# A change to a kernel

A Trainium2 kernel in raw Bass. Each change is traced through the code before it is run; then its result is given, and at the end why.

## The kernel

This version passes the check below. Parts that the changes do not touch are left out, as marked.

~~~python
import itertools
import concourse.bass as bass
from concourse import mybir
from contextlib import ExitStack
F32 = mybir.dt.float32
F32R = mybir.dt.float32r
ALU = mybir.AluOpType
ACT = mybir.ActivationFunctionType
AX = mybir.AxisListType
P = 128
BATCH, SEQ, D = 4, 512, 256
TOKENS = BATCH * SEQ
TPB = SEQ // P
TILES = TOKENS // P
DC = D // P
CTX = 1601
CT = -(-CTX // P)
CLAST = CTX - (CT - 1) * P
# ... lines 19 to 24 stand in the diff
HEADS, QD = 8, 64
HALF = QD // 2
KEYS, TOPK, EXPERTS = 32, 4, 256
QC = HEADS * QD // P
FIRSTS = EXPERTS // KEYS
EVICTED = 2
ATT_SCALE = float(D) ** -0.5
class Stage:
    def __init__(self, nc, ctx, name, sems=None):
        self.nc, self.ctx, self.name, self.sems = nc, ctx, name, sems or ctx
    def sb(self, name, shape, dt=F32):
        return self.ctx.enter_context(self.nc.sbuf_tensor(f"{self.name}_{name}", shape, dt))
    def ps(self, name, shape, dt=F32):
        return self.ctx.enter_context(self.nc.psum_tensor(f"{self.name}_{name}", shape, dt))
    def sem(self, name):
        return self.sems.enter_context(self.nc.semaphore(f"{self.name}_{name}"))
def context_pieces(d, keep, b):
    par = b % 2
    th, tl, ch, cl, raw = (keep[n] for n in ("cTh", "cTl", "cNh", "cNl", "raw"))
    out = []
    for k in range(DC):
        for a in range(0, CTX, SEQ):
            e = min(a + SEQ, CTX)
            out.append((d["ctxT"][b, k * P:(k + 1) * P, a:e], lambda s, n=e - a: raw[:, s, 0:n],
                        th[par][:, k, a:e], tl[par][:, k, a:e]))
# ... lines 50 to 58 stand in the diff
        pe.matmul(out, lh, rh, start=(i == 0), stop=False)
        pe.matmul(out, lh, rl, start=False, stop=False)
        last = pe.matmul(out, ll, rh, start=False, stop=(i == n - 1))
    return last
def rstd_tail(dve, link, ve, root, y, t, u, rstd):
    link(dve.reciprocal(y, root))
# ... lines 65 to 67 left out
def stage_gru(nc, keep, d, ctx, sems):
    x_all, ident, mv2 = keep["x"], keep["ident"], keep["mv2"]
    Mh, Ml, WvTh, WvTl = keep["Mh"], keep["Ml"], keep["WvTh"], keep["WvTl"]
    q0h, q0l = keep["qT0"]
    st = Stage(nc, ctx, "gru", sems)
    LEFT = keep["moments_left"]
    ZB = 3
    w = st.sb("w", [P, 4, DC, D])
    wa = st.sb("wa", [P, 2, DC, D])
    wvT = st.sb("wvT", [P, DC, D])
    wh = st.sb("wh", [P, 4, DC, D], F32R)
    wl = st.sb("wl", [P, 4, DC, D], F32R)
    xTh = st.sb("xTh", [P, 2, DC, SEQ], F32R)
    xTl = st.sb("xTl", [P, 2, DC, SEQ], F32R)
    xn = st.sb("xn", [P, 2, TPB, D])
    wout = st.sb("wout", [P, 2 * DC, D])
# ... lines 84 to 89 left out
    bout = st.sb("bout", [P, D])
# ... lines 91 to 95 left out
    pT = keep["pR"][:, 0:DC]
    pP = keep["pQ"]
    pOs = [bank.rearrange("p (t d) -> p t d", d=D) for bank in (keep["pR"][:, DC], keep["pA"][:])]
    GATES = ("Wz_f", "Wh_f", "Wz_b", "Wh_b")
    ld_x0 = [st.sem(f"ld_x0{t}") for t in range(TPB)]
    ld_x = [st.sem(f"ld_x{b}") for b in range(BATCH)]
    ld_w = [st.sem(f"ld_{n}") for n in GATES]
    ld_wa, ld_wv, ld_bias, ld_bout, ld_wout = (
        st.sem(n) for n in ("ld_wa", "ld_wv", "ld_bias", "ld_bout", "ld_wout"))
    xn0_ready, x0T_mm, x0Th_ready, x0Tl_ready, mhalf_set = (
        st.sem(n) for n in ("xn0_ready", "x0T_mm", "x0Th_ready", "x0Tl_ready", "mhalf_set"))
    dve_chain, ident_set, ident_ready, table_set = (st.sem(n) for n in ("dve_chain", "ident_set", "ident_ready", "table_set"))
    ve_ready, root_ready, nbias_ready = st.sem("ve_ready"), st.sem("root_ready"), st.sem("nbias_ready")
    half_ready, offset1_ready, offset_ready = st.sem("half_ready"), st.sem("offset1_ready"), st.sem("offset_ready")
    wh_ready, wl_pool, wl_dve = st.sem("wh_ready"), st.sem("wl_pool"), st.sem("wl_dve")
    prep_mm, prep_hi, prep_lo = st.sem("prep_mm"), st.sem("prep_hi"), st.sem("prep_lo")
    xn_ready, xT_mm, xTh_ready, xTl_ready = (st.sem(n) for n in ("xn_ready", "xT_mm", "xTh_ready", "xTl_ready"))
    proj_mm, gates, g_ready, zg_ready, h_ready = (
        st.sem(n) for n in ("proj_mm", "gates", "g_ready", "zg_ready", "h_ready"))
    ve2_ready, q0_mm, q0_high, q0_low = (st.sem(n) for n in ("ve2_ready", "q0_mm", "q0_high", "q0_low"))
    xb_ready, out_mm, x2_ready = st.sem("xb_ready"), st.sem("out_mm"), st.sem("x2_ready")
    ld_piece = [st.sem(f"ld_piece{n}") for n in range(RAW)]
    piece_hi, piece_lo, pad_set = st.sem("piece_hi"), st.sem("piece_lo"), st.sem("pad_set")
    pieces = context_pieces(d, keep, 0)
    keep["gru"] = {"gates": gates, "g_ready": g_ready, "h_ready": h_ready, "xb_ready": xb_ready, "out_mm": out_mm,
                   "x2_ready": x2_ready, "q0_low": q0_low, "piece_lo": piece_lo, "pad_set": pad_set,
                   "offset_ready": offset_ready, "rstd": rstd, "offset": offset, "hT": hT, "wout": wout, "pO": pOs}
    FIRST = 6
    LATE = BATCH * 2 * DC - 2
    LASTU = BATCH * 2 * DC - 1
    UNITS = 2 * DC
    DENSE = 13
    HALVED = (2 * UNITS - 1, 2 * UNITS + 2, LASTU - 2)
    def pieces_at(n):
        left = BATCH * UNITS - FIRST
        return range(PIECES * (n - FIRST) // left, PIECES * (n + 1 - FIRST) // left) if n >= FIRST else range(0)
    def sync(sp):
        def x_tile(eng, t):
            eng.dma_start(x_all[:, t], d["x"][0, t * P:(t + 1) * P, :]).then_inc(ld_x0[t], 16)
        def gate(eng, m):
            eng.dma_start(w[:, m], d[GATES[m]].rearrange("(k p) n -> p k n", p=P)).then_inc(ld_w[m], 16)
        x_tile(sp, 0)
        x_tile(sp, 2)
        gate(sp, 1)
        for b in range(1, BATCH):
            sp.dma_start(x_all[:, b * TPB:(b + 1) * TPB, :],
                         d["x"][b].rearrange("(t p) d -> p t d", p=P)).then_inc(ld_x[b], 16)
            if b == 1:
                gate(sp, 3)
        for m, n in enumerate(("xWq", "xWk")):
            sp.dma_start(wa[:, m], d[n].rearrange("(k p) n -> p k n", p=P)).then_inc(ld_wa, 16)
        sp.dma_start(wvT[:], d["xWvT"].rearrange("(k p) n -> p k n", p=P)).then_inc(ld_wv, 16)
        sp.dma_start(wout[:], d["W_out"].rearrange("(k p) n -> p k n", p=P)).then_inc(ld_wout, 16)
# ... lines 149 to 154 stand in the diff
        pool.wait_ge(ident_set, 1)
        pool.affine_select(out=ident[:], in_=ident[:], compare_op=ALU.not_equal, fill=1.0, base=0,
                           pattern=[[-1, P]], channel_multiplier=1).then_inc(ident_ready, 1)
        pool.memset(mhalf[:], -0.5).then_inc(mhalf_set, 1)
        pool.wait_ge(mhalf_set, 1)
        def inverse_roots(ready, a, e):
            if ready <= BATCH:
                pool.wait_ge(ve_ready, ready)
            pool.tensor_tensor(rstd[:, a:e], ve[:, a:e], mhalf[:].broadcast_to([P, e - a]), ALU.pow)\
# ... lines 164 to 166 left out
        for m in (1, 3):
            if m == 3:
                inverse_roots(2, TPB, 2 * TPB)
                pool.wait_ge(root_ready, 2)
                pool.tensor_tensor(offset[:, TPB:2 * TPB], nmean[:, TPB:2 * TPB], rstd[:, TPB:2 * TPB], ALU.mult)\
                    .then_inc(offset1_ready, 1)
            pool.wait_ge(wh_ready, m + 1)
# ... lines 174 to 186 stand in the diff
                return range(1, TPB) if u == UNITS - 1 else range(0)
            return range(u, u + 1)
        for b in range(BATCH):
            for u in range(UNITS):
                n = b * UNITS + u
                if n < LATE:
                    piece_lows([n])
                pool.wait_ge(gates, 3 * n + 1)
                pool.wait_ge(g_ready, n + 1)
# ... lines 196 to 209 left out
                for t in biased(b, u):
                    xb = x_all[:, b * TPB + t]
                    pool.tensor_tensor(xb, xb, bout[:], ALU.add).then_inc(xb_ready, 1)
        piece_lows(range(LATE, BATCH * UNITS))
    def scalar(act):
# ... lines 215 to 222 left out
        def weight_high(m):
            act.wait_ge(ld_w[m], 16)
            act.activation(wh[:, m], w[:, m], ACT.Copy).then_inc(wh_ready, 1)
        def high(b):
# ... lines 227 to 229 left out
            for k in range(DC):
                last = act.activation(xTh[:, b % 2, k], pT[:, k], ACT.Copy)
            last.then_inc(xTh_ready, 1)
        def normalise(b, tiles):
# ... lines 234 to 241 left out
            for t in tiles:
                i = b % BATCH * TPB + t
                last = act.activation(xn[:, b % 2, t], x_all[:, i], ACT.Identity, scale=rstd[:, i:i + 1],
# ... lines 245 to 248 left out
        for k in range(DC):
            act.wait_ge(x0T_mm, k + 1)
            act.activation(xTh[:, 0, k], pT[:, k], ACT.Copy).then_inc(x0Th_ready, 1)
        for m in range(1, 4):
            weight_high(m)
        act.wait_ge(ld_bias, 16)
        act.wait_ge(nbias_ready, 1)
        for b in range(BATCH):
# ... lines 257 to 264 stand in the diff
                act.wait_ge(proj_mm, 2 * n + 1)
                if n >= ZB:
                    act.wait_ge(h_ready, n - ZB + 1)
                zp = pP[:, (2 * n) % 4]
                act.activation(z[:, n % ZB], zp, ACT.Sigmoid,
                               bias=bias[:, 2 * way, ch:ch + 1]).then_inc(gates, 1)
                act.activation(c[:, n % ZB], zp, ACT.Sigmoid, scale=-1.0,
                               bias=nbias[:, 2 * way, ch:ch + 1]).then_inc(gates, 1)
                if n == 2:
                    high(1)
                if n == LASTU:
                    for k in range(DC):
                        act.wait_ge(q0_mm, k + 1)
                        act.activation(q0h[:, k], pT[:, k], ACT.Copy).then_inc(q0_high, 1)
                act.wait_ge(proj_mm, 2 * n + 2)
                if n >= 2:
                    act.wait_ge(g_ready, n - 1)
                act.activation(sg[:, u % 2], pP[:, (2 * n + 1) % 4], ACT.Sigmoid,
                               bias=bias[:, 2 * way + 1, ch:ch + 1]).then_inc(gates, 1)
# ... lines 284 to 291 left out
                if n == UNITS - 2:
                    act.wait_ge(prep_mm, 1)
                    act.activation(Mh[:], pOs[0], ACT.Copy).then_inc(prep_hi, 1)
                if n == UNITS:
                    act.wait_ge(ld_wv, 16)
                    act.activation(WvTh[:], wvT[:], ACT.Copy).then_inc(prep_hi, 1)
    def vector(dve):
# ... lines 299 to 310 left out
        def low(b):
# ... lines 312 to 314 left out
            for k in range(DC):
                last = dve.tensor_tensor(xTl[:, b % 2, k], pT[:, k], xTh[:, b % 2, k].bitcast(F32),
                                         ALU.subtract)
            last.then_inc(xTl_ready, 1)
        def weight_low(m):
            dve.wait_ge(wh_ready, m + 1)
            dve.tensor_tensor(wl[:, m], w[:, m], wh[:, m].bitcast(F32), ALU.subtract).then_inc(wl_dve, 1)
# ... lines 322 to 340 left out
        for t in range(TPB):
            dve.tensor_scalar(xn[:, 0, t], x_all[:, t], mv1[:, t, 0:1], rstd[:, t:t + 1],
                              ALU.subtract, ALU.mult).then_inc(xn0_ready, 1)
        weight_low(0)
        for k in range(DC):
            dve.wait_ge(x0Th_ready, k + 1)
            dve.tensor_tensor(xTl[:, 0, k], pT[:, k], xTh[:, 0, k].bitcast(F32), ALU.subtract)\
# ... lines 348 to 353 left out
        def candidate(n):
            u, way, ch = n % UNITS, n % UNITS // DC, n % DC
            dve.wait_ge(gates, 3 * n + 3)
# ... lines 357 to 359 left out
            dve.scalar_tensor_tensor(out=g[:, u % 2], in0=hp, scalar=bias_half[:, 2 * way + 1, ch:ch + 1],
                                     in1=sg[:, u % 2], op0=ALU.add, op1=ALU.max).then_inc(g_ready, 1)
        dve.wait_ge(half_ready, 1)
        candidate(0)
        def scan(b, u):
            n = b * UNITS + u
            dve.wait_ge(zg_ready, n + 1)
            dve.wait_ge(gates, 3 * n + 2)
            if b >= 2 and u == 0:
                dve.wait_ge(out_mm, TPB * (b - 1))
# ... lines 370 to 372 left out
            dve.tensor_tensor_scan(hT[:, b % 2, u], keepg, add, 0.0, ALU.mult, ALU.add).then_inc(h_ready, 1)
        def residual(b, half):
            dve.wait_ge(xb_ready, TPB * b + 2 * half + 2)
            dve.wait_ge(out_mm, TPB * b + 2 * half + 2)
            xb = x_all[:, b * TPB + 2 * half:b * TPB + 2 * half + 2, :]
            dve.tensor_tensor(xb, pOs[half], xb, ALU.add).then_inc(x2_ready, 1)
# ... lines 379 to 384 left out
        for b in range(BATCH):
            for u in range(UNITS):
# ... lines 387 to 389 left out
                if n == LASTU:
                    residual(BATCH - 2, 0)
                    for k in range(DC):
                        dve.wait_ge(q0_high, k + 1)
                        dve.tensor_tensor(q0l[:, k], pT[:, k], q0h[:, k].bitcast(F32), ALU.subtract).then_inc(q0_low, 1)
# ... lines 395 to 403 left out
                if n == UNITS - 1:
                    dve.wait_ge(prep_hi, 1)
                    dve.tensor_tensor(Ml[:], pOs[0], Mh[:].bitcast(F32), ALU.subtract).then_inc(prep_lo, 1)
                if n == UNITS + 1:
                    variances(3)
                if n == UNITS + 2:
                    dve.wait_ge(prep_hi, 2)
                    dve.tensor_tensor(WvTl[:], wvT[:], WvTh[:].bitcast(F32), ALU.subtract).then_inc(prep_lo, 1)
# ... lines 412 to 418 left out
    def tensor(pe):
# ... lines 420 to 457 left out
        def output(b, t):
            if t == 0:
                pe.wait_ge(h_ready, UNITS * (b + 1))
# ... lines 461 to 468 left out
            last.then_inc(out_mm, 1)
# ... lines 470 to 475 left out
        def dense(count):
            for _ in range(count):
                pe.matmul(pP[:, 3, 0:P], ident[:], ident[:], start=True, stop=True)
# ... lines 479 to 482 left out
        for b in range(BATCH):
            if b >= 1:
                pe.wait_ge(xTl_ready, b)
            for j in range(2 * UNITS):
                n = 2 * UNITS * b + j
                way, ch, m = j // (2 * DC), (j // 2) % DC, j % 2
                if n >= 4:
                    if m == 0:
                        pe.wait_ge(gates, 3 * ((n - 4) // 2) + 2)
                    else:
                        pe.wait_ge(gates, 3 * ((n - 4) // 2) + 3)
                        pe.wait_ge(g_ready, (n - 4) // 2 + 1)
                if n == 0:
                    first_projection()
                    continue
                cols = slice(ch * P, (ch + 1) * P)
                if n in (1, 2 * DC, 2 * DC + 1):
# ... lines 500 to 512 left out
                    continue
# ... lines 514 to 523 left out
def stage_attention(nc, keep, d, ctx, sems):
    x_all, ident, mv2, mv3 = keep["x"], keep["ident"], keep["mv2"], keep["mv3"]
    Mh, Ml, WvTh, WvTl = keep["Mh"], keep["Ml"], keep["WvTh"], keep["WvTl"]
    cTh, cTl, cNh, cNl = keep["cTh"], keep["cTl"], keep["cNh"], keep["cNl"]
# ... lines 528 to 531 left out
    RING = 3
    GROUPS = [range(i, min(i + 4, CT)) for i in range(0, CT, 4)]
    NG = len(GROUPS)
# ... lines 535 to 537 left out
    def at_tile(g):
        out = []
        for word in (ODD if g % 2 else EVEN).split():
            kind, _, back = word.partition("-")
            a = g - int(back or 0)
            if 0 <= a < TILES:
                out.append((kind[0], a, int(kind[1:] or 0)))
# ... lines 545 to 573 left out
        return [it for j in range(KB) for it in between_scores(g, j)]
    SLOTS = [at_tile(g) for g in range(TILES + 3)]
    ring = [it for slot in SLOTS for it in slot if it[0] in "XQPO"]
    place = {it: n for n, it in enumerate(ring)}
    halved = {it: n for n, it in enumerate([it for it in ring if it[0] != "O"])}
    st = Stage(nc, ctx, "att", sems)
# ... lines 580 to 586 stand in the diff
    part = st.sb("part", [P, 2, 2])
    rowsum = st.sb("rowsum", [P, 2])
    rinv = st.sb("rinv", [P, TPB])
    stats = st.sb("stats", [P, TILES, 6])
# ... lines 591 to 597 stand in the diff
    gru = keep["gru"]
    LASTB, UNITS = BATCH - 1, 2 * DC
    dve_chain, xn_ready = st.sem("dve_chain"), st.sem("xn_ready")
    root_ready, ve_ready, root3_ready, ve3_ready = (
        st.sem(n) for n in ("root_ready", "ve_ready", "root3_ready", "ve3_ready"))
    ld_piece = [st.sem(f"ld_piece{n}") for n in range(RAW)]
    piece_hi, piece_lo, pad_set = st.sem("piece_hi"), st.sem("piece_lo"), st.sem("pad_set")
# ... lines 605 to 610 stand in the diff
                   "ld_key": ld_key, "bank_free": bank_free, "last_x": place[("X", BATCH + 1, DC - 1)] + 1}
    pieces = [p for b in range(1, BATCH) for p in context_pieces(d, keep, b)]
    for k in range(DC):
        pieces.append((d["fWq"][k * P:(k + 1) * P, :], lambda s: keep["raw"][:, s], keep["wqh"][:, k], keep["wql"][:, k]))
    def pieces_at(g):
        b, q = g // TPB, -(-PIECES // TPB)
        if b + 1 >= BATCH:
            n = PIECES * (BATCH - 1) + g - TPB * (BATCH - 1)
            return range(n, min(n + 1, len(pieces)))
        return range(b * PIECES + min(q * (g % TPB), PIECES), b * PIECES + min(q * (g % TPB + 1), PIECES))
    def wait_recurrence(eng):
        eng.wait_ge(gru["out_mm"], TILES)
        eng.wait_ge(gru["h_ready"], BATCH * UNITS)
        eng.wait_ge(gru["xb_ready"], TILES)
    def wait_context(eng, i):
        if i == 0:
            wait_recurrence(eng)
        b, n = i // PIECES + 1, i % PIECES
        if b == BATCH:
            eng.wait_ge(score_mm, KB * TPB * (BATCH - 1))
        if 2 <= b < BATCH:
            if n < DC * -(-CTX // SEQ):
                eng.wait_ge(score_mm, KB * TPB * (b - 1))
            else:
                eng.wait_ge(value_mm, NG * TPB * (b - 1))
    def half(it, which, n):
        kind, a, i = it
        bank = pR[:, n % RING]
        if kind == "X":
# ... lines 640 to 650 stand in the diff
            eng.wait_ge(score_mm, KB * TPB * (BATCH - 1))
        elif kind == "X" and a >= 2:
            eng.wait_ge(bank_full, place[("Q", a - 1, DC - 1)] + 1)
        elif kind == "Q" and a >= 2:
            eng.wait_ge(score_mm, KB * TPB * (a - 1))
        elif kind == "P" and a >= 2:
            eng.wait_ge(value_mm, NG * (a // 2 * 2 - 1) + i + 1)
    def sync(sp):
        sp.wait_ge(gru["piece_lo"], PIECES)
# ... lines 660 to 665 stand in the diff
        sp.dma_start(keep["down"][:], d["downT"].rearrange("(k p) n -> p k n", p=P)).then_inc(ld_key, 16)
        sp.wait_ge(zeroed, 1)
        for h in range(2):
            q = 2 * h * HALF
            sp.dma_start(key[q:q + KEYS - FIRSTS, q:q + HALF], d["keys"][0, FIRSTS:KEYS]).then_inc(ld_key, 16)
            sp.dma_start(key[q + KEYS - FIRSTS:q + KEYS, q:q + HALF], d["keys"][0, 0:FIRSTS]).then_inc(ld_key, 16)
            q += HALF
            sp.dma_start(key[q:q + HALF, q:q + HALF], d["keys"][1]).then_inc(ld_key, 16)
        sp.wait_ge(ld_key, 112)
    def gpsimd(pool):
        pool.memset(key[:], 0.0).then_inc(zeroed, 1)
        def roots(n, a, e):
            pool.wait_ge(ve_ready, n)
            pool.tensor_tensor(rstd[:, a:e], ve[:, a:e], mhalf[:].broadcast_to([P, e - a]), ALU.pow)\
                .then_inc(root_ready, 1)
        def new_roots(b):
            a, e = b * TPB, (b + 1) * TPB
            pool.wait_ge(ve3_ready, b + 1)
            pool.tensor_tensor(rstd3[:, a:e], ve3[:, a:e], mhalf[:].broadcast_to([P, TPB]), ALU.pow)\
                .then_inc(root3_ready, 1)
# ... lines 686 to 691 stand in the diff
            if g > TPB and g % TPB == 0:
                new_roots(g // TPB - 2)
            for i in pieces_at(g):
# ... lines 695 to 700 stand in the diff
        def high(it):
            n = place[it]
            act.wait_ge(bank_full, n + 1)
            wait_overwrite(act, it)
            to, bank = half(it, 0, n)
            act.activation(to, bank, ACT.Copy).then_inc(bank_high, 1)
        def values_high(p):
            act.wait_ge(value_mm, 2 * NG * (p + 1))
            if p >= 1:
# ... lines 710 to 718 stand in the diff
                act.wait_ge(ld_bq, 16)
                act.wait_ge(piece_lo, len(pieces))
            if j < EVICTED:
                act.wait_ge(query_mm, j + 1)
                act.activation(keep["raw"][:, j], pS[:, j], ACT.Identity, bias=bq[:, j:j + 1]).then_inc(query_read, 1)
        act.wait_ge(gru["offset_ready"], LASTB + 1)
        for t in range(TPB):
            i = TPB + t
            last = act.activation(xn[:, t], x_all[:, i], ACT.Identity, scale=gru["rstd"][:, i:i + 1],
                                  bias=gru["offset"][:, i:i + 1])
        last.then_inc(xn_ready, 1)
        for g in range(TILES + 3):
# ... lines 731 to 733 left out
            for it in SLOTS[g]:
                if it[0] == "E":
                    act.wait_ge(max_ready, g + 1)
                    if g >= 2:
                        act.wait_ge(bank_full, place[("P", g - 2, NG - 1)] + 1)
                        act.wait_ge(rinv_ready, g - 1)
                    full = (KB - 1) * WIDE
                    act.activation(prob[:, g % 2, 0:full].rearrange("p (b n) -> p b n", n=WIDE),
                                   pS[:, 0:KB - 1, 0:WIDE], ACT.Exp, bias=nmax[:, g % 2:g % 2 + 1],
                                   scale=ATT_SCALE, accum_out=part[:, g % 2, 0:1]).then_inc(exp_ready, 1)
                    act.activation(prob[:, g % 2, full:CTX], pS[:, KB - 1, 0:CTX - full], ACT.Exp,
                                   bias=nmax[:, g % 2:g % 2 + 1], scale=ATT_SCALE,
# ... lines 746 to 755 left out
    def vector(dve):
# ... lines 757 to 763 left out
        def normalise(b):
# ... lines 765 to 770 left out
            for t in range(TPB):
                i = (b % BATCH) * TPB + t
                mv, by = (mv2, rstd) if b < BATCH else (mv3, rstd3)
                last = dve.tensor_scalar(xn[:, t], x_all[:, i], mv[:, i, 0:1], by[:, i:i + 1],
                                         ALU.subtract, ALU.mult)
            last.then_inc(xn_ready, 1)
        def low(it):
# ... lines 778 to 783 stand in the diff
            n = place[("O", g, 0)]
            dve.wait_ge(bank_full, n + 1)
            dve.scalar_tensor_tensor(out=x_all[:, g], in0=pR[:, n % RING, 0:D], scalar=rinv[:, g % TPB:g % TPB + 1],
                                     in1=x_all[:, g], op0=ALU.mult, op1=ALU.add).then_inc(bank_free, 1)
        def values_low(p):
# ... lines 789 to 791 left out
            to, hi = (v[:].rearrange("p c n -> p (c n)") for v in (vT[1], vT[0]))
            dve.tensor_tensor(to, pA[:], hi.bitcast(F32), ALU.subtract).then_inc(value_low, 1)
        def new_moments(g):
            dve.wait_ge(bank_free, place[("O", g, 0)] + 1)
            link(dve.bn_stats(stats[:, g], x_all[:, g]))
            dve.bn_aggr(mv3[:, g], stats[:, g]).then_inc(x3_ready, 1)
        def row_max(g):
            h = g % 2
            for j in range(KB):
# ... lines 801 to 806 left out
                last = dve.tensor_reduce(mx[:, h, j:j + 1], pS[:, j, 0:min(SPANS[j][1], CTX) - SPANS[j][0]], AX.X,
# ... lines 808 to 812 left out
        def left_moments(b):
            dve.wait_ge(gru["x2_ready"], 2 * (b + 1))
# ... lines 815 to 821 left out
        def last_residual(half):
            a = LASTB * TPB + 2 * half
            dve.wait_ge(gru["out_mm"], a + 2)
            dve.wait_ge(gru["xb_ready"], a + 2)
            dve.tensor_tensor(x_all[:, a:a + 2], gru["pO"][half], x_all[:, a:a + 2], ALU.add)\
                .then_inc(gru["x2_ready"], 1)
        for g in range(TILES + 3):
# ... lines 829 to 834 stand in the diff
            if g < TILES:
                row_max(g)
            if g == 0:
                left_moments(2)
                last_residual(0)
                last_residual(1)
            for it in SLOTS[g]:
                if it in early(g):
                    continue
# ... lines 844 to 863 left out
    def tensor(pe):
        def wait_gates(j):
            if j == 0:
                pe.wait_ge(gru["q0_low"], DC)
                pe.wait_ge(gru["piece_lo"], DC * -(-CTX // SEQ))
                pe.wait_ge(gru["pad_set"], 2)
            n = (BATCH * UNITS - 2) + j // 2
            if j % 2 == 0:
                pe.wait_ge(gru["gates"], 3 * n + 2)
            else:
                pe.wait_ge(gru["gates"], 3 * n + 3)
                pe.wait_ge(gru["g_ready"], n + 1)
        def last_output(t):
            pe.wait_ge(gru["h_ready"], BATCH * UNITS)
            pe.wait_ge(gru["x2_ready"], 2 * LASTB - 1 + t // 2)
            for k in range(UNITS):
                last = pe.matmul(gru["pO"][t // 2][:, t % 2], gru["hT"][:, LASTB % 2, k, t * P:(t + 1) * P],
                                 gru["wout"][:, k], start=(k == 0), stop=(k == UNITS - 1))
            last.then_inc(gru["out_mm"], 1)
        def scores(g):
            b, t = g // TPB, g % TPB
            if b >= 1:
                pe.wait_ge(bank_free, place[("Q", b, DC - 1)] + 1)
            if b >= 1 and t == 0:
                pe.wait_ge(piece_lo, PIECES * b)
                pe.wait_ge(pad_set, 2)
# ... lines 890 to 902 left out
        def item(it):
            kind, a, i = it
            if kind in "AB":
                p, ch = a // 2, "AB".index(kind)
                if kind == "A":
                    pe.wait_ge(bank_free, place[("P", a + 1, i)] + 1)
                    if i == 0 and p >= 1:
                        pe.wait_ge(value_low, p)
                    if i == 0 and p == 0:
# ... lines 912 to 924 stand in the diff
                if i == 0:
                    pe.wait_ge(bank_free, place[("X", BATCH, DC - 1)] + 1)
                    pe.wait_ge(piece_lo, len(pieces))
                    pe.wait_ge(exp_ready, 2 * TILES)
                cols = slice(i * P, (i + 1) * P)
# ... lines 930 to 934 left out
            if n >= RING:
                pe.wait_ge(bank_free, n - RING + 1)
            if n == RING - 1:
                pe.wait_ge(gru["x2_ready"], 2 * BATCH - 1)
            bank = pR[:, n % RING]
            if kind == "X":
                pe.wait_ge(xn_ready, a)
                for t in range(TPB):
                    last = pe.transpose(bank[:, t * P:(t + 1) * P], xn[:, t, i * P:(i + 1) * P], ident[:])
            elif kind == "Q":
                pe.wait_ge(bank_free, place[("X", a, DC - 1)] + 1)
                last = split_products(pe, bank, [
                    ((Mh[:, k, i * P:(i + 1) * P], Ml[:, k, i * P:(i + 1) * P]), (xT[0][:, k], xT[1][:, k]))
# ... lines 948 to 957 stand in the diff
                last = split_products(pe, bank[:, 0:D], [
                    ((vT[0][:, k, cols], vT[1][:, k, cols]), (WvTh[:, k], WvTl[:, k])) for k in range(DC)])
            last.then_inc(bank_full, 1)
        for g in range(TILES + 3):
            if g < TILES:
# ... lines 963 to 970 left out
def stage_ffn(nc, keep, d, ctx, sems):
    x_all, ident, mv3, rstd3, mhalf = (keep[n] for n in ("x", "ident", "mv3", "rstd3", "mhalf"))
    raw, pQ, key, bq = (keep[n] for n in ("raw", "pQ", "key", "bq"))
    wqh, wql = keep["wqh"], keep["wql"]
    PER = 2
    GROUPS = TILES // PER
# ... lines 977 to 986 left out
    BATCHES = [range(0, 1), range(1, 2), range(2, 4), range(4, 6), range(6, GROUPS)]
# ... lines 988 to 990 left out
    st = Stage(nc, ctx, "ffn", sems)
# ... lines 992 to 994 left out
    st.sb("down", [P, DC, D])
    down = keep["down"]
    dnh, dnl = (st.sb(n, [P, DC, D], F32R) for n in ("dnh", "dnl"))
    up = st.sb("up", [P, DC, D])
    identr = st.sb("identr", [P, P], F32R)
    xh = st.sb("xh", [P, HALVED, D], F32R)
# ... lines 1001 to 1007 left out
    xn = st.sb("xn", [P, 2, TPB, D])
# ... lines 1009 to 1030 left out
    pT = pW = st.ps("pT", [P, DC, SEQ])
# ... lines 1032 to 1038 left out
    def query(c, a, e):
        return raw[:, c, a:e] if a < SEQ else qT[:, c, a - SEQ:e - SEQ]
    def expert_bank(m):
        return (pT[:, 0], pT[:, 1], pO[:, 0], pO[:, 1])[m % 4]
    ld_small, ld_up = st.sem("ld_small"), st.sem("ld_up")
    pair_ready, const_ready, dve_chain = (st.sem(n) for n in ("pair_ready", "const_ready", "dve_chain"))
    ve3_ready, rstd3_ready, k2_ready, kinv_ready, bve_ready, brstd_ready = (
        st.sem(n) for n in ("ve3_ready", "rstd3_ready", "k2_ready", "kinv_ready", "bve_ready", "brstd_ready"))
    down_high, down_low = st.sem("down_high"), st.sem("down_low")
    keyn_ready, key_mm, key_ready = st.sem("keyn_ready"), st.sem("key_mm"), st.sem("key_ready")
    xn_ready, xT_mm, xTh_ready, xTl_ready = (st.sem(n) for n in ("xn_ready", "xT_mm", "xTh_ready", "xTl_ready"))
    query_mm, query_read, expert_mm, expert_read, gelu_ready = (
        st.sem(n) for n in ("query_mm", "query_read", "expert_mm", "expert_read", "gelu_ready"))
    mv_ready, avg_mm, bn_ready = st.sem("mv_ready"), st.sem("avg_mm"), st.sem("bn_ready")
    sq_ready, sq_pool, norm_mm, n2_ready, nlog_ready, nroot_ready, ninv_ready = (
        st.sem(n) for n in ("sq_ready", "sq_pool", "norm_mm", "n2_ready", "nlog_ready", "nroot_ready", "ninv_ready"))
    q_ready_dve, q_ready_pool, q_ready_act = (st.sem(n) for n in ("q_ready_dve", "q_ready_pool", "q_ready_act"))
    score_mm, s_ready, raised, top_ready, e_ready, picked_ready, near_ready = (
        st.sem(n) for n in ("score_mm", "s_ready", "raised", "top_ready", "e_ready", "picked_ready", "near_ready"))
    weights_ready, rest_ready, prod_done, pool_chain, part_pool, part_act, part_dve, weight_mm, h_ready, out_mm = (
        st.sem(n) for n in ("weights_ready", "rest_ready", "prod_done", "pool_chain", "part_pool", "part_act", "part_dve", "weight_mm",
                            "h_ready", "out_mm"))
    y_ready, y_added, stored = st.sem("y_ready"), st.sem("y_added"), st.sem("stored")
    x_high, x_low = st.sem("x_high"), st.sem("x_low")
    def wait_output(eng, i):
        if i < ADDED:
            eng.wait_ge(y_ready, i + 1)
        else:
            eng.wait_ge(y_added, i - ADDED + 1)
# ... lines 1068 to 1073 left out
    def wait_squares(eng, n, c):
        if n == 0 and c < ACT_CHUNKS:
            eng.wait_ge(sq_ready, c + 1)
        elif n < 2:
            eng.wait_ge(sq_pool, QC * n + c + 1 - ACT_CHUNKS)
        else:
            eng.wait_ge(sq_ready, ACT_CHUNKS + QC * (n - 2) + c + 1)
    def wait_query(eng, n, chunks):
        if n < FIRST_POOL:
            eng.wait_ge(q_ready_dve, QC * n + chunks)
        elif n < FIRST_ACT:
            eng.wait_ge(q_ready_pool, QC * (n - FIRST_POOL) + chunks)
        else:
            eng.wait_ge(q_ready_act, QC * (n - FIRST_ACT) + chunks)
# ... lines 1088 to 1093 left out
    def outer(eng, i, a, b, factor=None):
# ... lines 1095 to 1101 left out
    def wait_attention(eng):
        eng.wait_ge(att["query_mm"], QC)
        eng.wait_ge(att["query_read"], EVICTED)
        eng.wait_ge(att["x3_ready"], TILES)
        eng.wait_ge(att["root3_ready"], BATCH - 1)
    def sync(sp):
        wait_attention(sp)
        sp.dma_start(affine[:], d["bn"]).then_inc(ld_small, 16)
        sp.dma_start(up[:], d["up"].rearrange("(c p) n -> p c n", p=P)).then_inc(ld_up, 16)
        o = d["out"].rearrange("b (t p) d -> (b t) p d", p=P)
        for i in range(TILES):
            wait_output(sp, i)
            sp.dma_start(o[i], x_all[:, i]).then_inc(stored, 16)
        sp.wait_ge(stored, 16 * TILES)
    def gpsimd(pool):
# ... lines 1117 to 1135 left out
        pool.tensor_copy(identr[:], ident[:]).then_inc(x_low, 1)
        for b in range(HALVED // TPB):
# ... lines 1138 to 1140 left out
            for i in range(b * TPB, (b + 1) * TPB):
                pool.tensor_tensor(xl[i], x_all[:, i], xh[:, i].bitcast(F32), ALU.subtract).then_inc(x_low, 1)
# ... lines 1143 to 1156 left out
        def selected(i):
            pool.wait_ge(picked_ready, i + 1)
            pool.tensor_tensor(near[:, (i // PER) % 2, i % PER], e[:, (i // PER) % 2, i % PER, :, REST:PAIR],
                               picked[:, i % 2], ALU.subtract).then_inc(near_ready, 1)
# ... lines 1161 to 1194 left out
    def scalar(act):
# ... lines 1196 to 1215 left out
        for b in range(1, BATCH):
# ... lines 1217 to 1220 left out
            if b == 1:
                act.activation(dnh[:], down[:], ACT.Copy).then_inc(down_high, 1)
        def expert_raw(m):
            b, c = m // DC, m % DC
            act.wait_ge(expert_mm, m + 1)
            act.activation(gT[:, c, b * SEQ:(b + 1) * SEQ], expert_bank(m), ACT.Copy).then_inc(expert_read, 1)
# ... lines 1227 to 1251 left out
        def norm_roots(k):
# ... lines 1253 to 1256 left out
            act.activation(nfirst[:, 0:m], nlog[:, 0:m], ACT.Exp, scale=-0.5).then_inc(nroot_ready, 1)
# ... lines 1258 to 1267 left out
        def read_output(i):
            act.wait_ge(out_mm, i + 1)
            act.activation(x_all[:, i], pO[:, i % 2, 0:D], ACT.Copy).then_inc(y_ready, 1)
# ... lines 1271 to 1279 left out
        def head_products(i):
# ... lines 1281 to 1283 left out
            for h in range(*SPLIT[i]):
                for j in range(FIRSTS):
                    last = act.activation(prod[:, i % PB, h, j * KEYS:(j + 1) * KEYS],
                                          near[:, n % 2, t, h, FIRSTS:NEAR], ACT.Copy,
                                          scale=first[:, n % 2, t, h, j:j + 1])
# ... lines 1289 to 1332 left out
    def vector(dve):
# ... lines 1334 to 1338 left out
        def need(count):
            dve.wait_ge(dve_chain, count)
# ... lines 1341 to 1363 left out
        for b in range(1, BATCH):
            for j in range(QC):
                last = moments(b * QC + j)
                if j == 1 and b + 1 < BATCH:
# ... lines 1368 to 1371 left out
                    else:
                        dve.wait_ge(down_high, 1)
                        dve.tensor_tensor(dnl[:], down[:], dnh[:].bitcast(F32), ALU.subtract).then_inc(down_low, 1)
# ... lines 1375 to 1453 left out
        def weight_steps(n, a=0, e=PER):
# ... lines 1455 to 1458 left out
            rows = slice(a * HEADS, e * HEADS)
# ... lines 1460 to 1493 left out
        def weigh(i):
# ... lines 1495 to 1497 left out
            if i >= 2:
                dve.wait_ge(out_mm, i - 1)
            if i == TILES - 1:
                for c in range(DC):
                    dve.tensor_tensor(hT[:, i % 2, c], last_sum(c), gT[:, c, i * P:(i + 1) * P], ALU.mult)\
                        .then_inc(h_ready, 1)
                return
            dve.tensor_tensor(hT[:, i % 2], pW[:, i % 2, 0:DC * P].rearrange("p (c n) -> p c n", n=P),
                              gT[:, :, i * P:(i + 1) * P], ALU.mult).then_inc(h_ready, 1)
        normed()
        squares(0)
        for _ in inverse_norm_steps(0):
# ... lines 1510 to 1547 left out
        for _ in final:
# ... lines 1549 to 1551 left out
        for _ in weight_steps(GROUPS - 1, 1, 2):
# ... lines 1553 to 1556 left out
        for i in range(ADDED, TILES):
            if i == LASTS:
                weigh(LASTS + 1)
            dve.wait_ge(out_mm, i + 1)
            dve.tensor_tensor(x_all[:, i], pO[:, i % 2, 0:D], x_all[:, i], ALU.add).then_inc(y_added, 1)
    def tensor(pe):
# ... lines 1563 to 1603 left out
        def sum_heads(i):
            if i >= 2:
                pe.wait_ge(h_ready, i - 1)
# ... lines 1607 to 1618 left out
        def sum_last():
            i = TILES - 1
            pe.wait_ge(h_ready, i - 1)
# ... lines 1622 to 1633 left out
        def mix(i):
# ... lines 1635 to 1644 left out
            pe.wait_ge(h_ready, i + 1)
            for c in range(DC):
                if i == TILES - 1 and c > 0:
                    pe.wait_ge(h_ready, i + 1 + c)
                last = pe.matmul(pO[:, i % 2, 0:D], hT[:, i % 2, c], up[:, c], start=(c == 0 and i >= ADDED),
                                 stop=(c == DC - 1))
            last.then_inc(out_mm, 1)
# ... lines 1652 to 1655 left out
        pe.wait_ge(att["bank_free"], att["last_x"])
        pe.wait_ge(att["query_read"], EVICTED)
        for b in range(1, BATCH):
            if b >= 2:
                pe.wait_ge(xTl_ready, b - 1)
            for j in range(QC):
# ... lines 1662 to 1669 left out
                if j == 1 and b == BATCH - 1:
                    pe.wait_ge(keyn_ready, 1)
                    pe.transpose(pK[:, 0:P], keyn[:], ident[:]).then_inc(key_mm, 1)
# ... lines 1673 to 1723 left out
def program(nc, d):
    with ExitStack() as ctx:
        st = Stage(nc, ctx, "keep")
        keep = {"x": st.sb("x", [P, TILES, D]), "ident": st.sb("ident", [P, P]), "mv2": st.sb("mv2", [P, TILES, 2]),
                "mv3": st.sb("mv3", [P, TILES, 2]), "moments_left": BATCH - 2}
# ... lines 1729 to 1736 left out
        keep["raw"] = st.sb("raw", [P, RAW, SEQ])
# ... lines 1738 to 1743 left out
        with ExitStack() as sems:
            with ExitStack() as inner:
# ... lines 1746 to 1748 left out
                keep["pR"] = context.ps("pR", [P, 3, SEQ])
                with ExitStack() as first:
                    gru = stage_gru(nc, keep, d, first, sems)
# ... lines 1752 to 1754 left out
            with nc.Block() as block:
                @block.sync
                def _(sp):
# ... lines 1758 to 1761 left out
                def _(pool):
# ... lines 1763 to 1766 left out
                def _(act):
# ... lines 1768 to 1771 left out
                def _(dve):
# ... lines 1773 to 1776 left out
                def _(pe):
# ... lines 1778 to 1806 left out
~~~

## The check

Each version is built for the chip and then run in the instruction-level simulator with its race detector on. The run must end, and the outputs must be finite and agree with the reference within bounds. A version can fail by a data race, a semaphore race, a deadlock, NaN or inf, wrong values, a read of memory that it has not written, or a refusal by the build. The simulator fills memory that was never written with NaN and refuses most reads of bytes that still belong to an earlier tile.

## Change 1, to the kernel above

~~~diff
--- before.py
+++ after.py
@@ -19,6 +19,7 @@
 CPAD = CTX + CTX % 2
 PIECES = DC * -(-CTX // SEQ) + (CT - 1) // 2 + 1
 RAW = 4
+LONE, TAIL_LOADS = 96, 4
 LN_EPS = BN_EPS = 1e-5
 NORM_EPS = 1e-12
 LOG_EXP = "natural_log_exp_and_others"
@@ -50,9 +51,28 @@
     for t in range(0, CT - 1, 2):
         out.append((d["ctx"][b, t * P:(t + 2) * P, :].rearrange("(t p) d -> p t d", p=P),
                     lambda s: raw[:, s].rearrange("p (t d) -> p t d", d=D), ch[par][:, t:t + 2], cl[par][:, t:t + 2]))
-    out.append((d["ctx"][b, (CT - 1) * P:CTX, :], lambda s: raw[0:CLAST, s, 0:D],
-                ch[par][0:CLAST, CT - 1], cl[par][0:CLAST, CT - 1]))
+    out.append((d["ctx"][b, (CT - 1) * P:CTX, :], lambda s: raw[:, s], ch[par][:, CT - 1], cl[par][:, CT - 1]))
     return out
+def load_tail(eng, src, raw, loaded):
+    n, both = CLAST - 1, raw.rearrange("p (m d) -> p m d", d=D)
+    eng.dma_start(both[0:n], src[0:n].unsqueeze(1).broadcast_to([n, 2, D])).then_inc(loaded, 16)
+    eng.dma_start(both[n:2 * n, 1], src[0:n]).then_inc(loaded, 16)
+    eng.dma_start(both[n:n + 2, 0], src[n:n + 1].broadcast_to([2, D])).then_inc(loaded, 16)
+    eng.dma_start(both[LONE:LONE + 1, 0], src[n:n + 1]).then_inc(loaded, 16)
+def tail_high(act, raw, keys, mixed, ident):
+    n = CLAST
+    act.activation(keys[0:n + 1], raw[0:n + 1, 0:D], ACT.Copy, scale=ident[0:n + 1, n:n + 1])
+    act.activation(keys[LONE:LONE + 1], raw[LONE:LONE + 1, 0:D], ACT.Copy)
+    act.activation(raw[0:n, 0:D].bitcast(F32R), raw[0:n, 0:D], ACT.Copy)
+    return act.activation(mixed, raw[:, D:2 * D], ACT.Copy)
+def tail_low(pool, raw, keys, mixed):
+    a, e = CLAST - 1, CLAST + 1
+    pool.tensor_tensor(keys[0:e], raw[0:e, 0:D], keys[0:e].bitcast(F32), ALU.subtract)
+    return pool.tensor_tensor(mixed[0:a], raw[0:a, D:2 * D], mixed[0:a].bitcast(F32), ALU.subtract)
+def is_tail(i):
+    return i % PIECES == PIECES - 1
+def arrived(i):
+    return sum(16 * (TAIL_LOADS if is_tail(j) else 1) for j in range(i % RAW, i + 1, RAW))
 def split_products(pe, out, pairs):
     n = len(pairs)
     for i, ((lh, ll), (rh, rl)) in enumerate(pairs):
@@ -149,6 +169,9 @@
         for n, (src, raw, _, _) in enumerate(pieces):
             if n >= RAW:
                 sp.wait_ge(piece_lo, n - RAW + 1)
+            if is_tail(n):
+                load_tail(sp, src, raw(n % RAW), ld_piece[n % RAW])
+                continue
             sp.dma_start(raw(n % RAW), src).then_inc(ld_piece[n % RAW], 16)
     def gpsimd(pool):
         pool.memset(ident[:], 0.0).then_inc(ident_set, 1)
@@ -174,13 +197,17 @@
             pool.tensor_tensor(wl[:, m], w[:, m], wh[:, m].bitcast(F32), ALU.subtract).then_inc(wl_pool, 1)
         for m in (keep["cTh"][0], keep["cTl"][0]):
             pool.memset(m[:, :, CTX:CPAD].bitcast(F32), 0.0).then_inc(pad_set, 1)
-        pool.wait_ge(pad_set, 2)
+        pool.memset(keep["cNh"][0][:, CT - 1].bitcast(F32), 0.0).then_inc(pad_set, 1)
+        pool.wait_ge(pad_set, 3)
         pool.wait_ge(ld_bout, 16)
         def piece_lows(units):
             for n in units:
                 for i in pieces_at(n):
                     pool.wait_ge(piece_hi, i + 1)
                     _, raw, hi, lo = pieces[i]
+                    if is_tail(i):
+                        tail_low(pool, raw(i % RAW), hi, lo).then_inc(piece_lo, 1)
+                        continue
                     pool.tensor_tensor(lo, raw(i % RAW), hi.bitcast(F32), ALU.subtract).then_inc(piece_lo, 1)
         def biased(b, u):
             if b == 0 and u >= 1:
@@ -257,8 +284,12 @@
             for u in range(UNITS):
                 n, way, ch = b * UNITS + u, u // DC, u % DC
                 for i in pieces_at(n):
-                    act.wait_ge(ld_piece[i % RAW], 16 * (i // RAW + 1))
-                    _, raw, hi, _ = pieces[i]
+                    act.wait_ge(ld_piece[i % RAW], arrived(i))
+                    _, raw, hi, lo = pieces[i]
+                    if is_tail(i):
+                        act.wait_ge(pad_set, 3)
+                        tail_high(act, raw(i % RAW), hi, lo, ident).then_inc(piece_hi, 1)
+                        continue
                     act.activation(hi, raw(i % RAW), ACT.Copy).then_inc(piece_hi, 1)
                 if n in HALVED[1:]:
                     high(b + 1)
@@ -580,7 +611,7 @@
     rstd3, mhalf = keep["rstd3"], keep["mhalf"]
     xT1, key, bq = keep["qT0"], keep["key"], keep["bq"]
     xn = st.sb("xn", [P, TPB, D])
-    prob = st.sb("prob", [P, 2, CTX])
+    prob = st.sb("prob", [P, 2, CT * P])
     mx = st.sb("mx", [P, 2, KB])
     nmax = st.sb("nmax", [P, 2])
     tmax = st.sb("tmax", [P, 2])
@@ -591,7 +622,8 @@
     ve, rstd, ve3 = (st.sb(n, [P, TILES]) for n in ("ve", "rstd", "ve3"))
     qT1 = [st.sb(n, [P, DC, SEQ], F32R) for n in ("qT1h", "qT1l")]
     qT = (qT0, qT1)
-    pT = [st.sb(n, [P, CT, 2 * P], F32R) for n in ("pTh", "pTl")]
+    pT = [st.sb(n, [P, CT - 1, 2 * P], F32R) for n in ("pTh", "pTl")]
+    pLast = st.sb("pLast", [P, 2, 2 * P], F32R)
     vT = [st.sb(n, [P, DC, 2 * P], F32R) for n in ("vTh", "vTl")]
     halves(st, keep, 1)
     pS, pA, pR = keep["pQ"], keep["pA"], keep["pR"]
@@ -605,6 +637,7 @@
     bank_full, bank_high, bank_free = st.sem("bank_full"), st.sem("bank_high"), st.sem("bank_free")
     score_mm, max_ready, exp_ready, rinv_ready = (st.sem(n) for n in ("score_mm", "max_ready", "exp_ready", "rinv_ready"))
     value_mm, value_high, value_low, x3_ready = (st.sem(n) for n in ("value_mm", "value_high", "value_low", "x3_ready"))
+    spread = st.sem("spread")
     zeroed, ld_key, ld_bq = st.sem("zeroed"), st.sem("ld_key"), st.sem("ld_bq")
     query_mm, query_read = st.sem("query_mm"), st.sem("query_read")
     keep["att"] = {"query_mm": query_mm, "query_read": query_read, "x3_ready": x3_ready, "root3_ready": root3_ready,
@@ -640,11 +673,12 @@
             return (xT if a <= BATCH else xT1)[which][:, i], bank
         if kind == "Q":
             return qT[a % 2][which][:, i], bank
+        if kind == "P" and i == NG - 1:
+            return pLast[:, :, a % 2 * P:(a % 2 + 1) * P], bank[:, 0:P].unsqueeze(1).broadcast_to([P, 2, P])
         if kind == "P":
-            rows = CLAST if GROUPS[i][-1] == CT - 1 else P
             m = len(GROUPS[i])
-            return pT[which][0:rows, GROUPS[i][0]:GROUPS[i][0] + m, a % 2 * P:(a % 2 + 1) * P], \
-                bank[0:rows, 0:m * P].rearrange("p (t n) -> p t n", n=P)
+            return pT[which][:, GROUPS[i][0]:GROUPS[i][0] + m, a % 2 * P:(a % 2 + 1) * P], \
+                bank[:, 0:m * P].rearrange("p (t n) -> p t n", n=P)
     def wait_overwrite(eng, it):
         kind, a, i = it
         if kind == "X" and a == BATCH + 1:
@@ -660,6 +694,9 @@
         for n, (src, raw, _, _) in enumerate(pieces):
             if n >= RAW:
                 sp.wait_ge(piece_lo, n - RAW + 1)
+            if is_tail(n):
+                load_tail(sp, src, raw(n % RAW), ld_piece[n % RAW])
+                continue
             sp.dma_start(raw(n % RAW), src).then_inc(ld_piece[n % RAW], 16)
         sp.dma_start(bq[:], d["fbq"]).then_inc(ld_bq, 16)
         sp.wait_ge(score_mm, KB * TPB * (BATCH - 1))
@@ -686,6 +723,7 @@
         wait_recurrence(pool)
         for m in (cTh[1], cTl[1]):
             pool.memset(m[:, :, CTX:CPAD].bitcast(F32), 0.0).then_inc(pad_set, 1)
+        pool.memset(cNh[1][:, CT - 1].bitcast(F32), 0.0).then_inc(pad_set, 1)
         for g in range(TILES):
             if g == TPB - 1:
                 roots(1, 2 * TPB, TILES)
@@ -695,6 +733,9 @@
                 pool.wait_ge(piece_hi, i + 1)
                 wait_context(pool, i)
                 _, raw, hi, lo = pieces[i]
+                if is_tail(i):
+                    tail_low(pool, raw(i % RAW), hi, lo).then_inc(piece_lo, 1)
+                    continue
                 pool.tensor_tensor(lo, raw(i % RAW), hi.bitcast(F32), ALU.subtract).then_inc(piece_lo, 1)
         new_roots(TILES // TPB - 2)
     def scalar(act):
@@ -710,9 +751,13 @@
                 act.wait_ge(bank_full, place[("O", 2 * p - 1, 0)] + 1)
             act.activation(vT[0][:].rearrange("p c n -> p (c n)"), pA[:], ACT.Copy).then_inc(value_high, 1)
         def piece_high(i):
-            act.wait_ge(ld_piece[i % RAW], 16 * (i // RAW + 1))
+            act.wait_ge(ld_piece[i % RAW], arrived(i))
             wait_context(act, i)
-            _, raw, hi, _ = pieces[i]
+            _, raw, hi, lo = pieces[i]
+            if is_tail(i):
+                act.wait_ge(pad_set, 3)
+                tail_high(act, raw(i % RAW), hi, lo, ident).then_inc(piece_hi, 1)
+                return
             act.activation(hi, raw(i % RAW), ACT.Copy).then_inc(piece_hi, 1)
         def query(j):
             if j == 0:
@@ -778,6 +823,12 @@
             n = place[it]
             dve.wait_ge(bank_high, halved[it] + 1)
             wait_overwrite(dve, it)
+            if it[0] == "P" and it[2] == NG - 1:
+                bank, (keys, mixed) = pR[:, n % RING, 0:P], (half(it, 0, n)[0][:, m] for m in range(2))
+                dve.tensor_tensor(mixed[CLAST - 1:P], bank[0:CLAST - 1], keys[0:CLAST - 1].bitcast(F32), ALU.subtract)
+                dve.tensor_tensor(keys[LONE:P], bank[LONE:P], keys[LONE:P].bitcast(F32), ALU.subtract)\
+                    .then_inc(bank_free, 1)
+                return
             to, bank = half(it, 1, n)
             dve.tensor_tensor(to, bank, half(it, 0, n)[0].bitcast(F32), ALU.subtract).then_inc(bank_free, 1)
         def output(g):
@@ -829,6 +880,8 @@
             if 0 <= g - 1 < TILES:
                 h = (g - 1) % 2
                 dve.wait_ge(exp_ready, 2 * g)
+                dve.tensor_copy(prob[:, h, CTX:], prob[:, h, CTX - 1:CTX].broadcast_to([P, CT * P - CTX]))\
+                    .then_inc(spread, 1)
                 link(dve.tensor_tensor(rowsum[:, h:h + 1], part[:, h, 0:1], part[:, h, 1:2], ALU.add))
                 dve.reciprocal(rinv[:, (g - 1) % TPB:(g - 1) % TPB + 1], rowsum[:, h:h + 1])\
                     .then_inc(rinv_ready, 1)
@@ -912,13 +965,17 @@
                         pe.wait_ge(gru["x2_ready"], 2 * BATCH)
                         pe.wait_ge(gru["piece_lo"], PIECES)
                 for kt in GROUPS[i]:
-                    rows, par = (CLAST if kt == CT - 1 else P), (a // TPB) % 2
+                    par = (a // TPB) % 2
                     out = pA[:, ch * 2 * P:(ch + 1) * 2 * P]
-                    l = [c[par][0:rows, kt, ch * P:(ch + 1) * P] for c in (cNh, cNl)]
-                    r = [t[0:rows, kt] for t in pT]
+                    l = [c[par][:, kt, ch * P:(ch + 1) * P] for c in (cNh, cNl)]
+                    if kt == CT - 1:
+                        pe.matmul(out, l[0], pLast[:, 0], start=False, stop=False)
+                        last = pe.matmul(out, l[1], pLast[:, 1], start=False, stop=True)
+                        continue
+                    r = [t[:, kt] for t in pT]
                     pe.matmul(out, l[0], r[0], start=(kt == 0), stop=False)
                     pe.matmul(out, l[0], r[1], start=False, stop=False)
-                    last = pe.matmul(out, l[1], r[0], start=False, stop=(kt == CT - 1))
+                    last = pe.matmul(out, l[1], r[0], start=False, stop=False)
                 last.then_inc(value_mm, 1)
                 return
             if kind == "F":
@@ -948,10 +1005,10 @@
                     for k in range(DC)])
             elif kind == "P":
                 pe.wait_ge(exp_ready, 2 * a + 1 if (GROUPS[i][-1] + 1) * P <= (KB - 1) * WIDE else 2 * a + 2)
+                if i == NG - 1:
+                    pe.wait_ge(spread, a + 1)
                 for m, kt in enumerate(GROUPS[i]):
-                    rows = CLAST if kt == CT - 1 else P
-                    last = pe.transpose(bank[0:rows, m * P:(m + 1) * P], prob[:, a % 2, kt * P:kt * P + rows],
-                                        ident[:])
+                    last = pe.transpose(bank[:, m * P:(m + 1) * P], prob[:, a % 2, kt * P:(kt + 1) * P], ident[:])
             else:
                 pe.wait_ge(value_low, a // 2 + 1)
                 cols = slice(a % 2 * P, (a % 2 + 1) * P)
~~~

### Trace

1. Hunks in order.
   - `LONE=96`, `TAIL_LOADS=4`.
   - The tail piece passes `raw[:, s]` and full 128-partition hi/lo slices; new `load_tail`, `tail_high`, `tail_low`, `is_tail`, `arrived`.
   - GRU: sync calls `load_tail`; Pool zeroes `cNh[0][:, CT-1]` and waits `pad_set` 3; Pool and ACT get tail branches.
   - Attention buffers: `prob` is 1664 wide, `pT` has 12 tiles, `pLast` and semaphore `spread` are new.
   - Attention: new `half` for the last P group, matching sync/Pool/ACT branches, a two-part DVE `low`, the DVE `tensor_copy` into the `prob` padding, two value matmuls for tile 12, and full-width transposes waiting on `spread`.

2. Constants. CT=13, CLAST=1601-1536=65, PIECES=8+6+1=15, and the groups are 0-3, 4-7, 8-11, {12}, so NG=4. Group NG-1 holds tile 12 alone, so `bank[:, 0:P]` covers it.

3. Does the load fill all that is read? With n=64, DMA 1 fills partitions 0-63 in both halves. DMA 2 fills 64-127 half 1, DMA 3 fills 64-65 half 0 with row 64, and DMA 4 fills 96 half 0. They are disjoint. ACT reads `raw[0:66, 0:D]`, partition 96 half 0, `raw[0:65, 0:D]` and `raw[:, D:2*D]`; every byte is covered.

4. Do four DMAs on one semaphore confuse a wait? GRU i=14 is slot 2 with loads 2, 6, 10, 14, so `arrived` gives 48+64=112, the full total. The Trainium skill's DMA page warns that partial counts prove nothing when DMAs share a semaphore; here only the full sum is awaited. Attention i=18 needs 128, and its DMA is issued after `piece_lo` 15, hence after the wait for 112. Tails 29 and 44 use slots 1 and 0. Pieces 45 and 46 give remainders 0 and 1, so they are plain.

5. Values in `keys` and `mixed`. Column 65 of `ident` is 1 only on partition 65. ACT leaves `keys[0:65]`=0, `keys[65]`=hi(v64), `keys[96]`=hi(v64). It then rounds `raw[0:65]` in place and writes hi(v) to all of `mixed`. Pool makes `keys[0:65]`=hi(v)-0, `keys[65]`=v64-hi=lo(v64), and `mixed[0:64]`=lo(v). Partition 65 of raw is not rounded, as required. The ACT ops have no read after write among themselves, only a write after a read on a FIFO engine. Rows 66-95 and 97-127 of `keys` come from the memset.

6. Is the memset ordered before the tail? Both ACT branches wait `pad_set` 3, and the third increment is that memset. The GRU increment also follows the Pool `affine_select` that writes `ident`. Batch 2 reuses parity 0, whose zero rows nobody disturbs. PE still waits only `pad_set` 2, but the values wait on `piece_lo`, which follows `piece_hi`, which follows the 3. No cycle forms: Pool's memsets precede its `piece_hi` waits.

7. ACT now writes the lo buffer. Can it overtake matmuls reading the old batch? `wait_context(act, i)` runs first and for tail n=14 requires `value_mm >= 16*(b-1)`, covering batch b-2. Parity 1's first write is behind `wait_recurrence`, as is the new Pool memset. SP reuses a raw slot only after `piece_lo`, and Pool's last op carries that increment.

8. Probability side. `spread` fills columns 1601-1663 with column 1600, so the transpose gives partitions 65-127 p64. ACT writes hi(p) to both planes. DVE writes `mixed[64:128]`=lo(p[0:64]) from partitions 0-63, then `keys[96:128]`=lo(p64). The two SBUF/PSUM inputs of each op start on the same partition, 0 or 96, and only one is PSUM. The second op's region is untouched by the first.

9. Product. Plane 0 gives hi·hi on rows 0-64, lo(v64)·hi(p64) on row 65, hi(v64)·lo(p64) on row 96, and zero elsewhere. Plane 1 gives lo(v)·hi(p) on rows 0-63 and hi(v)·lo(p) on 64-127. That is the old three-term split. Accumulation starts at kt=0 and stops only on the last `pLast` matmul; `last` is bound in each group, so `value_mm` counts stay.

10. Hazards on the `prob` padding. DVE spread for tile a waits `exp_ready` 2(a+1); Exp for a≥2 has waited `bank_full` of P(a-2, 3), so PE finished reading the old padding. Exp a+2 writes column 1600 after `rinv_ready` a+1, behind the spread on DVE. PE waits `spread` a+1, which DVE posts at the head of slot a+1 in the same run as `rinv`. Could P(a,3) sit in PE slot a and block DVE's low before the spread? `EVEN` and `ODD` are left out; nothing printed places it so. The wait of Exp(g) on P(g-2, 3) fits P running one slot behind.

11. `pLast` reuse: the P wait for a=2, i=3 is `value_mm >= 4*1+4=8`, the full previous pair. `high` covers both planes after `wait_overwrite`, and `low` repeats that wait. The readers wait `bank_free` of P(a+1, 3), incremented by DVE's last op. Closed.

12. Space. `pT` falls from 26624 to 24576 bytes and `pLast` adds 2048, net zero; `prob` adds 504. Attention's own sum is 108736 → 109240 bytes with KB taken as 4. Visible keep buffers, with left-out shapes guessed, come to about 102772, giving roughly 212012 against about 212,800. The keep total cannot be formed exactly.

13. Does the 504-byte shift move an early write onto live GRU data? The small attention buffers move from about 16904 to 17408, still within `wh` (14336-22528 if the bases coincide). Its projections precede the scores on PE. `pLast` falls in GRU's `xn`, whose transposes are finished. The `halves` region is behind `wait_recurrence`.

14. Legality. Start partitions are 0, 64 and 96; ACT Copy with a pointer scale also appears in `head_products`; Pool touches SBUF only; `pLast` moving width is 256. No operand breaks a rule.

15. Weighing. No fault is met. The riskiest access is the widened transpose of `prob` columns 1601-1663, closed by `pe.wait_ge(spread, a + 1)` together with the Exp chain. Residual doubt lies in SBUF space and the unseen slot words. The forecast is a pass.

Verdict before the run: it passes the check (chance of passing: 83 in 100).

### Result

The version failed with a data race.

~~~text
RaceCondition: Single-core race (core 0)
WRITE(keep_raw) without proper synchronization with prior op READ(keep_raw) which is Activation instruction #99, but this WRITE is only synchronized with Activation instructions through #87.
Prior Instruction I-892 : ACT Activation wait:S[gru_pad_set]>=3 out=[dt.float32r@context_cNh0_set+3072:[[3328, 66], [1, 256]]] in=[dt.float32@keep_raw_set+1024:[[2048, 66], [1, 256]], 0, dt.float32@keep_ident_set+65:[[128, 66], [1, 1]], 0] func=ActivationFunctionType.Copy 
Current Instruction I-894 : ACT Activation out=[dt.float32r@keep_raw_set+1024:[[2048, 65], [1, 256]]] in=[dt.float32@keep_raw_set+1024:[[2048, 65], [1, 256]], 0, 1, 0] func=ActivationFunctionType.Copy 
~~~

## Trying a fix

The prior READ, I-892, is Activation #99: the first line of `tail_high`, which reads `raw[0:66, 0:D]` at offset 1024, slot 2, the GRU tail i = 14. The current WRITE, I-894, is the third line, which rounds `raw[0:65, 0:D]` in place over the same bytes. ACT is synchronized with itself only through #87, so no wait covers #99. The in-place line sets off the fault; step 5 saw this write after read and dismissed it as safe by FIFO order. A repair needs a completion count or an explicit drain between the first read of half 0 and the rounding. Placing the count on the `LONE` read covers both reads. Attention calls the same function for tails 14, 29 and 44; here it gets its own semaphore, with counts 1 to 3.

~~~diff
--- before.py
+++ after.py
@@ -60,8 +60,9 @@
     eng.dma_start(both[n:n + 2, 0], src[n:n + 1].broadcast_to([2, D])).then_inc(loaded, 16)
     eng.dma_start(both[LONE:LONE + 1, 0], src[n:n + 1]).then_inc(loaded, 16)
-def tail_high(act, raw, keys, mixed, ident):
+def tail_high(act, raw, keys, mixed, ident, read, count):
     n = CLAST
     act.activation(keys[0:n + 1], raw[0:n + 1, 0:D], ACT.Copy, scale=ident[0:n + 1, n:n + 1])
-    act.activation(keys[LONE:LONE + 1], raw[LONE:LONE + 1, 0:D], ACT.Copy)
+    act.activation(keys[LONE:LONE + 1], raw[LONE:LONE + 1, 0:D], ACT.Copy).then_inc(read, 1)
+    act.wait_ge(read, count)
     act.activation(raw[0:n, 0:D].bitcast(F32R), raw[0:n, 0:D], ACT.Copy)
     return act.activation(mixed, raw[:, D:2 * D], ACT.Copy)
@@ -137,4 +138,5 @@
     ld_piece = [st.sem(f"ld_piece{n}") for n in range(RAW)]
     piece_hi, piece_lo, pad_set = st.sem("piece_hi"), st.sem("piece_lo"), st.sem("pad_set")
+    tail_read = st.sem("tail_read")
     pieces = context_pieces(d, keep, 0)
     keep["gru"] = {"gates": gates, "g_ready": g_ready, "h_ready": h_ready, "xb_ready": xb_ready, "out_mm": out_mm,
@@ -289,5 +291,5 @@
                     if is_tail(i):
                         act.wait_ge(pad_set, 3)
-                        tail_high(act, raw(i % RAW), hi, lo, ident).then_inc(piece_hi, 1)
+                        tail_high(act, raw(i % RAW), hi, lo, ident, tail_read, 1).then_inc(piece_hi, 1)
                         continue
                     act.activation(hi, raw(i % RAW), ACT.Copy).then_inc(piece_hi, 1)
@@ -638,5 +640,5 @@
     score_mm, max_ready, exp_ready, rinv_ready = (st.sem(n) for n in ("score_mm", "max_ready", "exp_ready", "rinv_ready"))
     value_mm, value_high, value_low, x3_ready = (st.sem(n) for n in ("value_mm", "value_high", "value_low", "x3_ready"))
-    spread = st.sem("spread")
+    spread, tail_read = st.sem("spread"), st.sem("tail_read")
     zeroed, ld_key, ld_bq = st.sem("zeroed"), st.sem("ld_key"), st.sem("ld_bq")
     query_mm, query_read = st.sem("query_mm"), st.sem("query_read")
@@ -757,5 +759,5 @@
             if is_tail(i):
                 act.wait_ge(pad_set, 3)
-                tail_high(act, raw(i % RAW), hi, lo, ident).then_inc(piece_hi, 1)
+                tail_high(act, raw(i % RAW), hi, lo, ident, tail_read, i // PIECES + 1).then_inc(piece_hi, 1)
                 return
             act.activation(hi, raw(i % RAW), ACT.Copy).then_inc(piece_hi, 1)
~~~

The wait makes both reads of half 0 complete before the rounding starts, and the last copy reads only half 1. Each stage's count rises once per tail and each increment follows the previous wait, so neither a semaphore race nor a cycle forms. Two more semaphores are needed by this patch. The remaining risk is a fault hidden behind this one, in the attention tails, the `spread` order or the new `pLast` accesses, none of which this run reached with certainty. Chance of passing: 83 in 100.

The patched version passed the check.

The run confirms that a completion wait before the in-place rounding closes the race, in the simulator only; the patched version was not run on a chip. It cures the fault, and no part of the change is lost. It gives up the overlap of the rounding and the `mixed` copy with the two reads before them. The `LONE` read touches partition 96, outside the rounded rows. The separate semaphores and the counts 1 to 3 were tested only together.

## Why change 1 failed

The message gives the rule: program order on ACT alone does not order a write after a read. Before the change, SP's `piece_lo` wait came before each slot reload, and ACT only read `raw` during the splits.

The overlapping bytes cannot change the result of the first read: on rows 0-64 `tail_high` scales it by column 65 of `ident`, which is 0 there, so it writes zeros for rounded and unrounded values alike, and row 65 is not rounded. The patch supplies the order that the detector asks for and changes no value. The Trainium skill calls the ScalarE queue strict FIFO (PSUM page), has back-to-back ACTIVATEs overlap by about 93 ns (ScalarE page) and measures stale same-engine reads after writes (VectorE page), not this write after a read.

The trace in hindsight. Step 5 went wrong in assuming that strict FIFO issue satisfies the race detector. The kernel's own `pool.wait_ge(ident_set, 1)` between a memset and an in-place `affine_select` on one engine shows that same-engine accesses are ordered by semaphore here, although that pair is a write followed by a read and a write.

Step 14 checked legality only, and step 15 was wrong that no fault is met: it named the `prob` padding as the riskiest access, passing over this one. The patched version passed with the padding code unchanged.

Step 12's total rests on guessed shapes and an unprinted KB, and step 13 on coinciding bases; neither supports a finding. The counts 112 and 128 in step 4 and the product terms in step 9 recount correctly.

To carry over. When raw code adds an in-place rewrite of a buffer, list every earlier access to those bytes, on the same engine as well as on others, and find the semaphore wait or the explicit drain that covers its completion; FIFO issue did not satisfy this race detector for a write after a read on ACT.
